# A change to a kernel

A Trainium2 kernel in raw Bass. Each change is traced through the code before it is run; then its result is given, and at the end why.

## The kernel

This version passes the check below. Parts that the changes do not touch are left out, as marked.

~~~python
from contextlib import ExitStack
import numpy as np
import concourse.bass as bass
from concourse import mybir
ALU = mybir.AluOpType
ACT = mybir.ActivationFunctionType
F32 = mybir.dt.float32
F32R = mybir.dt.float32r
F16 = mybir.dt.float16
I32 = mybir.dt.int32
AX_X = mybir.AxisListType.X
P = 128
HEADS, DH = 16, 64
UNITS = 4
HPU = HEADS // UNITS
PPU = HPU // 2
# ... lines 17 to 19 left out
def xattn_ffn_kernel(nc, x, ctx, wq0, wk0, wv0, wo0, bo0, w_gate, w_up, w_down,
                     wq1, wk1, wv1, wo1, bo1, rhs, out):
    B, NQ, D = x.shape
    NK, DC = ctx.shape[1], ctx.shape[2]
    INNER = HEADS * DH
    HID = w_gate.shape[0]
    QT = NQ // P
    KT = D // P
    MT = INNER // P
    HC = HID // P
    HALF = MT // 2
    DCR = DC - P
    TOK = B * NK
    HB = 4
    HG = HB * NK
    GRP = 2 * HG
    NG = TOK // GRP
    SUB = [(0, P), (P, P), (2 * P, HG - 2 * P)]
    VR = (GRP + P - 1) // P
    SUBV = [(t * P, min(P, GRP - t * P)) for t in range(VR)]
# ... lines 40 to 42 left out
    W_UP = 64.0
    Q_DOWN, O_DOWN = DH ** -0.5 / W_UP, 1.0 / W_UP
# ... lines 45 to 48 left out
    with stack:
        def sb(name, shape, dt, where=stack):
            return where.enter_context(nc.sbuf_tensor(name, shape, dt))
# ... lines 52 to 54 left out
        vals_d = [nc.dram_tensor(f"vals_{l}", (2, TOK, INNER), F16).ap() for l in range(2)]
# ... lines 56 to 77 left out
        psum = stack.enter_context(nc.psum_tensor("psum", [P, 8, 512], F32))
        x16 = sb("x16", [P, QT, 2, D], F16)
        xT = [sb(f"xT{i}", [P, QT, 2, KT, P], F16) for i in range(2)]
        kb = [sb(f"kb{g}", [P, 2, 2, HALF, NK], F16) for g in range(2)]
        qT_h = [sb(f"qT_h{i}", [P, PPU, NQ], F16) for i in range(2)]
        qT_l = [sb(f"qT_l{i}", [P, PPU, NQ], F16) for i in range(2)]
        p16 = [sb(f"p16_{i}", [P, QT, 2, HPU, P], F16) for i in range(2)]
        nmr = [sb(f"nmr{i}", [P, QT], F32) for i in (1, 2, 3)]
        SC = psum[:, 0:2, 0:HPU * NK]
        OV = psum[:, 4, :].rearrange("p (a q) -> p a q", q=NQ)
# ... lines 88 to 93 stand in the diff
        raw_16 = raw_f2[:, :].bitcast(F16)
        w16 = [raw_16[:, i * HID:(i + 1) * HID] for i in range(4)]
        r_amax = sb("r_amax", [P, KT], F32, early)
        r_scale = sb("r_scale", [P, KT], F32, early)
# ... lines 98 to 117 stand in the diff
        s_kl = sem("s_kl")
        s_kp = sem("s_kp")
# ... lines 120 to 131 left out
        for l, (wk, wv) in enumerate(((wk0, wv0), (wk1, wv1))):
# ... lines 133 to 161 left out
        s_kv = sem("s_kv")
        s_kvh = sem("s_kvh")
        s_kvf = sem("s_kvf")
        s_sk = [sem(f"s_sk{i}") for i in range(2)]
        s_sv = [sem(f"s_sv{t}") for t in range(VR)]
        HALVES = INNER // 512
        KVL = 2 * MT + VR * HALVES
# ... lines 169 to 174 stand in the diff
                    for m in range(MT):
                        yield l, "k", m, half
                for t in range(VR):
                    for hf in range(HALVES):
                        yield l, "v", t, hf
        def kv_bank(j, kind, a):
            if kind == "k":
                return psum[:, 2 + j % RING, 0:HG]
            return psum[0:SUBV[a][1], 2 + j % RING, 0:512]
# ... lines 184 to 186 left out
        def kv_place(part, kind, a, b):
            if kind == "k":
                return ks[b][:, :, a // HALF, part, a % HALF, :]
            return vs[0:SUBV[a][1], part, a, b * 512:(b + 1) * 512]
# ... lines 191 to 198 left out
        s_q, s_qh, s_ql = sem("s_q"), sem("s_qh"), sem("s_ql")
        s_var = [sem(f"s_var{i}") for i in range(3)]
# ... lines 201 to 206 stand in the diff
        def turned_rows(b, part):
            return xT[home(b)][:, :, part, :, :]
        def batch_of(ap, b):
            return ap[bass.ds(b, 1)].rearrange("o p t d -> (o p) t d")
        def load_keys(sp, g, b, l):
            for a in range(2):
                rows = slice(a * DH, (a + 1) * DH)
                sp.dma_start(kb[g][rows, a].rearrange("p r m k -> p (r m k)"),
                             keys_d[l][rows, b, g].rearrange("p r m k -> p (r m k)")).then_inc(s_kb[g], 16)
        def turn_rows(sp, b, like):
            sp.wait_ge(s_x16l, b)
            if like <= 4:
                after(sp, s_q, UNITS * (like - 1))
            else:
                sp.wait_ge(s_q, UNITS * b)
            sp.dma_start_transpose(xT[home(like)][:, :, :, :, :].rearrange("p t r k q -> p (t r k) q"),
                                   x16[:, :, :, :].rearrange("p t r d -> p (t r d)")).then_inc(s_xd, 16)
        def turn(pe, dst, src):
            for k in range(KT):
                for t in range(QT):
                    last = pe.transpose(dst[:, k, t * P:(t + 1) * P], src[:, t, k * P:(k + 1) * P],
                                        (ident if src.dtype == F32 else ident16)[:, :])
            return last
        def product(pe, o, w, x, halved, **flags):
            if not halved:
                return pe.matmul(o, w, x, **flags)
            for b in range(2):
                last = pe.matmul(o[b * DH:(b + 1) * DH], w[:, b * DH:(b + 1) * DH], x, **flags)
            return last
        def queries(pe, u, l, b, o, halved):
            for a in range(PPU):
                w = slice((u * PPU + a) * P, (u * PPU + a + 1) * P)
                oo = o[:, a, :].rearrange("p (t q) -> p t q", q=P)
                terms = [(ww, part, k) for k in range(KT) for ww, part in
                         ((wq_h[l], 0), (wq_h[l], 1), (wq_l[l], 0))]
                for q, (ww, part, k) in enumerate(terms):
                    last = product(pe, oo, ww[:, k, w], xT[home(b)][:, :, part, k, :], halved, start=(q == 0),
                                   stop=(q == len(terms) - 1))
            last.then_inc(s_q, 1)
        def high(act, dst, src, scale=1.0):
            return act.activation(dst, src, ACT.Copy, scale=scale)
# ... lines 248 to 251 left out
        def cast_rows(act, b):
            act.wait_ge(s_xn, QT * (b + 1))
            after(act, s_xd, 16 * (b - 1))
            high(act, x16[:, :, 0, :], xn).then_inc(s_x16h, 1)
# ... lines 256 to 270 left out
        def shift(dve, k, mv, rs, count):
            dve.wait_ge(s_inv[k], count)
            dve.scalar_tensor_tensor(out=nmr[k][:, :], in0=mv[:, :, 0], scalar=-1.0, in1=rs[:, :],
                                     op0=ALU.mult, op1=ALU.mult).then_inc(s_nmr[k], 1)
        def low_rows(dve, b):
            dve.wait_ge(s_x16h, b)
            low(dve, x16[:, :, 1, :], xn, x16[:, :, 0, :]).then_inc(s_x16l, 1)
        def inverse(pool, k, ve, rs, count):
            pool.wait_ge(s_var[k], count)
            pool.tensor_tensor(rs[:, :], ve[:, :], half_neg[:, :], ALU.pow).then_inc(s_inv[k], 1)
        CONVERT_AT = {(1, 16): 0, (1, 20): 1, (1, 42): 2, (1, 46): 3, (2, 16): 4, (2, 20): 5}
        QO_AT = {(0, 43): 0, (0, 47): 1, (1, 6): 2, (1, 24): 3, (1, 50): 4, (2, 6): 5, (2, 24): 6, (3, 43): 7}
        QO_LOW_AT = {(i, j + 1): k for (i, j), k in QO_AT.items()}
        WEIGHT_AT = {5: 2, 9: 3, 17: 4, 20: 5}
        INTS_FROM = (KVL + 18, KVL + 23, KVT + 18, KVT + 23, KVT + 43, KVT + 48)
        WEIGHTS_AFTER = {(1, 0, 2): 0, (1, 0, 3): 1, (1, 1, 4): 2, (2, 0, 0): 3, (2, 0, 3): 5}
        SPLIT_AT = {(0, 20): 0, (0, 23): 1, (1, 29): 0, (1, 33): 1, (2, 29): 0, (2, 33): 1}
        with nc.Block() as block:
            @block.sync
            def _(sp):
                def load_half(n):
                    for (t0, rows), t in zip(SUB, range(3)):
                        src = ctx_t[n * HG + t0:n * HG + t0 + rows, :]
                        sp.dma_start(cx[n][0:rows, t, 0:DC], src).then_inc(s_cx[n], 16)
                def load_group(g):
                    t1 = (VR - 1) * P
                    src = ctx_t[g * GRP:(g + 1) * GRP, :]
                    sp.dma_start(cg[:, 0:VR - 1, :], src[0:t1, :].rearrange("(t p) c -> p t c", p=P)).then_inc(s_cg, 16)
                    sp.dma_start(cg[0:GRP - t1, VR - 1, :], src[t1:GRP, :]).then_inc(s_cg, 16)
# ... lines 300 to 328 left out
                def store_keys(i, l, half):
                    sp.wait_ge(s_kvf, RING + i * KVT + l * KVL + (half + 1) * MT)
# ... lines 331 to 334 left out
                def store_values(i, l, t):
                    t0, rows = SUBV[t]
                    sp.wait_ge(s_kvf, RING + i * KVT + l * KVL + 2 * MT + (t + 1) * HALVES)
                    for part in range(2):
                        sp.dma_start(vals_d[l][part, i * GRP + t0:i * GRP + t0 + rows, :],
                                     vs[0:rows, part, t, :]).then_inc(s_sv[t], 16)
# ... lines 341 to 368 left out
                for t in range(2, VR):
# ... lines 370 to 374 left out
                load_keys(sp, 1, 0, 0)
                sp.wait_ge(s_xn, QT * 2)
# ... lines 377 to 383 stand in the diff
                for t, value in ((ident, 0.0), (ident16, 0.0), (half_neg, -0.5), (eps, EPS)):
                    pool.memset(t[:, :], value).then_inc(s_z, 1)
# ... lines 386 to 389 left out
                for n in range(2):
                    pool.wait_ge(s_cx[n], 48)
                    for rows, ts in ((P, slice(0, 2)), (SUB[2][1], slice(2, 3))):
                        pool.tensor_copy(cx[n][0:rows, ts, DC:2 * P], cx[n][0:rows, ts, P:DC]).then_inc(s_cxd, 1)
                for done, j in ((0, 6), (3, 7)):
                    _, hi, lo, rows = kv_items[j]
                    pool.wait_ge(s_k[j], 16 * len(kv_items[j][0]))
                    pool.tensor_scalar(kv_raw[j], kv_raw[j], W_UP, None, ALU.mult).then_inc(s_kp, 1)
# ... lines 398 to 400 left out
                    pool.tensor_tensor(lo, kv_raw[j][0:rows, :], hi[0:rows, :], ALU.subtract).then_inc(s_kp, 1)
# ... lines 402 to 419 left out
                def paced(j):
                    pool.wait_ge(s_kvf, RING + j)
# ... lines 422 to 441 left out
            def _(act):
# ... lines 443 to 445 left out
                def split_half(n):
                    at, par = slice(n % 2 * HG, (n % 2 + 1) * HG), n // 2 % 2
                    act.wait_ge(s_ct, 2 * n + 1)
                    act.activation(c0h[par][:, at], psum[:, 0, 0:HG], ACT.Copy).then_inc(s_ch, 1)
# ... lines 450 to 452 left out
                    act.activation(c1[par][0:DCR, at], psum[0:DCR, 1, 0:HG], ACT.Copy).then_inc(s_ch, 1)
# ... lines 454 to 460 left out
                def high_tile(i, j, l, kind, a, b):
                    if kind == "k" and a == 0:
                        after(act, s_sk[b], 16 * (2 * i + l))
                    if kind == "v" and b == 0:
                        after(act, s_sv[a], 32 * (2 * i + l))
                    act.wait_ge(s_kv, i * KVT + j + 1)
                    act.activation(kv_place(0, kind, a, b), kv_source(j, kind, a), ACT.Copy,
                                   scale=O_DOWN).then_inc(s_kvh, 1)
# ... lines 469 to 471 left out
                def qo_high(k):
                    _, hi, lo, scale = qo_items[k]
# ... lines 474 to 480 stand in the diff
                        if i == 0 and j in WEIGHT_AT:
# ... lines 482 to 484 left out
                        if (i, j) in QO_AT:
                            qo_high(QO_AT[i, j])
                        if (i, j) == (NG - 1, 21):
                            act.wait_ge(s_xt, 1)
                            high(act, turned_rows(0, 0),
                                 FIRST.rearrange("p k (t q) -> p t k q", q=P)).then_inc(s_xh, 1)
                        if (i, j) == (NG - 1, 28):
                            act.wait_ge(s_q, 1)
                            high(act, qT_h[0][:, :, :], RG[0], Q_DOWN).then_inc(s_qh, 1)
                        if (i, j) == (NG - 1, 35):
# ... lines 495 to 498 left out
            def _(dve):
                def kv_low(j):
                    _, hi, lo, rows = kv_items[j]
                    dve.wait_ge(s_kh, j + 1)
                    dve.scalar_tensor_tensor(out=lo, in0=kv_raw[j][0:rows, :], scalar=W_UP, in1=hi[0:rows, :],
                                             op0=ALU.mult, op1=ALU.subtract).then_inc(s_kl, 1)
                def split_half(n):
                    at, par = slice(n % 2 * HG, (n % 2 + 1) * HG), n // 2 % 2
                    dve.wait_ge(s_ch, 3 * n + 1)
                    dve.tensor_tensor(c0l[par][:, at], psum[:, 0, 0:HG], c0h[par][:, at],
                                      ALU.subtract).then_inc(s_cl, 1)
                    dve.wait_ge(s_ch, 3 * n + 3)
                    dve.tensor_tensor(c1[par][DCR:P, at], psum[DCR:P, 1, 0:HG], c1t[DCR:P, :],
                                      ALU.subtract).then_inc(s_cl, 1)
                def split_group(g, part):
                    dve.wait_ge(s_cgh, 2 * (g - 1) + part + 1)
# ... lines 515 to 518 left out
                def low_tile(i, j, l, kind, a, b):
                    dve.wait_ge(s_kvh, i * KVT + j + 1)
                    dve.scalar_tensor_tensor(out=kv_place(1, kind, a, b), in0=kv_source(j, kind, a), scalar=O_DOWN,
                                             in1=kv_place(0, kind, a, b), op0=ALU.mult,
                                             op1=ALU.subtract).then_inc(s_kvf, 1)
# ... lines 524 to 526 left out
                def convert(j):
# ... lines 528 to 533 left out
                    if len(turned[j][1]) == KT:
                        o = o.rearrange("p (k t q) -> p k t q", k=KT, q=P)
                        i = i.rearrange("p (t k q) -> p k t q", k=KT, q=P)
                        for k in range(KT):
                            last = dve.tensor_copy(o[:, k], i[:, k])
                    else:
                        last = dve.tensor_copy(o, i)
                    last.then_inc(s_int, 1)
                def qo_low(k):
                    _, hi, lo, scale = qo_items[k]
                    dve.wait_ge(s_wh, k + 1)
                    dve.scalar_tensor_tensor(out=lo, in0=qo_raw[k], scalar=scale,
                                             in1=hi, op0=ALU.mult, op1=ALU.subtract).then_inc(s_wl, 1)
                def scales_of_rhs():
# ... lines 548 to 551 left out
                    dve.tensor_scalar(r_scale[:, :], r_amax[:, :], 1e-12, 1.0 / INT8_MAX, ALU.max,
                                      ALU.mult).then_inc(s_rq, 1)
# ... lines 554 to 557 left out
                    for t in range(KT):
                        dve.tensor_scalar(r_q[:, t, :], rt[:, t, :], r_inv[:, t:t + 1], INT8_MAX, ALU.mult,
                                          ALU.min).then_inc(s_rq, 1)
                def round_rhs():
# ... lines 562 to 564 left out
                    dve.tensor_scalar(r_q, r_q2, MAGIC, None, ALU.subtract).then_inc(s_rq, 1)
                def spread_scale(t):
# ... lines 567 to 570 left out
                    dve.tensor_scalar(r_sp, ident[:, :], 0.0, r_scale[:, t:t + 1], ALU.mult, ALU.add).then_inc(s_rq, 1)
                def place_rhs():
# ... lines 573 to 579 stand in the diff
                        if i == 0 and j in WEIGHT_AT:
                            kv_low(WEIGHT_AT[j])
# ... lines 582 to 605 left out
                        if (i, j) == (3, 18):
                            dve.wait_ge(s_rs, 1)
                            for t in range(QT):
                                dve.tensor_scalar(xn[:, t, :], x_in[:, t, :], mv1[:, t, 0:1], rs1[:, t:t + 1],
                                                  ALU.subtract, ALU.mult).then_inc(s_xn, 1)
# ... lines 611 to 614 left out
                        if (i, j) == (3, 28):
                            dve.wait_ge(s_qh, 1)
                            low_q(dve, 0, RG[0]).then_inc(s_ql, 1)
# ... lines 618 to 626 left out
            def _(pe):
                def turn_half(n):
# ... lines 629 to 631 left out
                    for k in range(2):
                        for (t0, rows), t in zip(SUB, range(3)):
                            last = pe.transpose(psum[:, k, t0:t0 + rows], cx[n % 2][0:rows, t, k * P:(k + 1) * P],
                                                ident[0:rows, 0:rows])
                        last.then_inc(s_ct, 1)
                def first_tiles():
                    h0, l0, h1 = c0h[0][:, 0:HG], c0l[0][:, 0:HG], c1[0][:, 0:HG]
                    for q, (w, r, s_need, need) in enumerate((
# ... lines 640 to 647 left out
                        for j in range(RING):
                            last = pe.matmul(kv_bank(j, "k", j), w[:, j * P:(j + 1) * P], r, start=(q == 0),
                                             stop=(q == 4))
                            if q == 4:
                                last.then_inc(s_kv, 1)
                def tile_product(i, j, l, kind, a, b):
# ... lines 654 to 663 left out
                    pe.wait_ge(s_kvf, i * KVT + j + 1)
                    o = kv_bank(j, kind, a)
                    h0, l0, h1 = c0h[par], c0l[par], c1[par]
                    if kind == "k":
                        w, ts = slice(a * P, (a + 1) * P), slice(b * HG, (b + 1) * HG)
                        terms = [(kf_h[0][l][:, w], h0[:, ts]), (kf_h[0][l][:, w], l0[:, ts]),
                                 (kf_l[0][l][:, w], h0[:, ts]), (kf_h[1][l][:, w], h1[:, ts]),
                                 (kf_l[1][l][:, w], h1[:, ts])]
                    else:
                        w = slice(b * 512, (b + 1) * 512)
                        ts = slice(SUBV[a][0], SUBV[a][0] + SUBV[a][1])
                        terms = [(h0[:, ts], kf_h[2][l][:, w]), (l0[:, ts], kf_h[2][l][:, w]),
                                 (h0[:, ts], kf_l[2][l][:, w]), (h1[:, ts], kf_h[3][l][:, w]),
                                 (h1[:, ts], kf_l[3][l][:, w])]
                    for q, (lhsT, r) in enumerate(terms):
                        last = pe.matmul(o, lhsT, r, start=(q == 0), stop=(q == len(terms) - 1))
                    last.then_inc(s_kv, 1)
                def turn_rhs():
                    pe.wait_ge(s_rr, 16)
                    pe.wait_ge(s_cl, 4)
                    for t in range(KT):
                        for k in range(KT):
                            last = pe.transpose(psum[:, 0, t * D + k * P:t * D + (k + 1) * P],
                                                rhs_raw[:, k * D + t * P:k * D + (t + 1) * P], ident[:, :])
                    last.then_inc(s_rt, 1)
                def turn_back():
                    pe.wait_ge(s_rq, 7)
                    for k in range(KT):
                        for t in range(KT):
                            last = pe.transpose(psum[:, 1, k * D + t * P:k * D + (t + 1) * P],
                                                r_q[:, t, k * P:(k + 1) * P], ident[:, :])
                    last.then_inc(s_rt, 1)
                def turn_scales(t, steps):
                    pe.wait_ge(s_rq, steps)
                    pe.transpose(psum[:, 0, t * P:(t + 1) * P], r_sp, ident[:, :]).then_inc(s_rt, 1)
                pe.sem_inc(s_kvf, RING)
# ... lines 700 to 706 stand in the diff
                            tile_product(i, j, *tile)
                        if i == 0 and j == 3:
# ... lines 709 to 766 left out
        s_pt = [sem(f"s_pt{i}") for i in range(UNITS)]
# ... lines 768 to 777 left out
        mid_rows = mid_d.rearrange("b (t p) d -> b p t d", p=P)
        out_rows = out.rearrange("b (t p) d -> b p t d", p=P)
# ... lines 780 to 785 stand in the diff
        LOW_DVE = (1, 4)
        LOW_POOL = tuple(c for c in range(HC) if c not in LOW_DVE)
        def uses(lay):
            out = []
            for u in range(UNITS):
                if lay[(u + 2) // UNITS] is not None:
# ... lines 792 to 842 left out
        for first, last in LOOPS:
            assert (last - first) % 2 == 0
            assert all(kinds[h] == kinds[first] for h in range(first, last))
        def bodies(eng, body, steps=(2, 2)):
            done = 0
            for (first, last), step in zip(LOOPS, steps):
                for h in range(done, first):
                    body(h, h, *kinds[h])
                with eng.Fori(first, last, step) as h:
                    for i in range(step):
                        body(h + i if i else h, first, *kinds[first])
                done = last
            for h in range(done, NB + 2):
                body(h, h, *kinds[h])
        with nc.Block() as block:
            @block.sync
            def _(sp):
                def load_values(g, at, l):
# ... lines 861 to 866 stand in the diff
                    sp.wait_ge(s_pl, QT * k + t + 1)
                    sp.dma_start_transpose(pT[v][:, :, t * P:(t + 1) * P],
                                           p16[v % 2][:, t, :, :, :].rearrange("p r h k -> p (r h k)")).then_inc(
                                               s_pt[v], 16)
                def turn_second_rows(b):
                    sp.wait_ge(s_x216l, b + 1)
                    after(sp, s_g, HC * b)
                    sp.dma_start_transpose(x2T[:, :, :, :, :].rearrange("p t r k q -> p (t r k) q"),
# ... lines 875 to 888 stand in the diff
                    if lay[-3] == 0:
                        b_mid = h - 3
                    if lay[-2] == 1:
                        b_out = h - 2 - B
                    if lay[-1] is not None:
                        b_res = h - 1 - lay[-1] * B
                    if lay[0] is not None:
                        at_own = (h - lay[0] * B) * NK
                    if lay[2] == 1:
# ... lines 898 to 903 stand in the diff
                            after(sp, s_x1, h - 1)
# ... lines 905 to 907 left out
                        if u == 0 and lay[0] is not None and like > 0:
                            sp.wait_ge(s_s, QT * n)
                            load_keys(sp, 1, h - lay[0] * B, lay[0])
                        if u == 2 and lay[1] is not None:
                            sp.wait_ge(s_s, QT * (n + 2))
                            load_keys(sp, 0, h + 1 - lay[1] * B, lay[1])
                        if turning:
                            turn_probabilities(n + u - 1, (u - 1) % UNITS, 0)
# ... lines 916 to 931 left out
                        if turning:
                            turn_probabilities(n + u - 1, (u - 1) % UNITS, 1)
# ... lines 934 to 941 left out
                        if u == 3 and lay[2] == 0 and like <= 2:
                            turn_rows(sp, h + 2, like + 2)
# ... lines 944 to 949 stand in the diff
                sp.wait_ge(s_ys, 16 * (B + 1))
                sp.wait_ge(s_yo, 16 * B)
            @block.tensor
            def _(pe):
                def scores(k, u, t, k_need, halved):
# ... lines 955 to 959 left out
                    for a in range(PPU):
                        o = SC[:, t, a * 2 * NK:(a + 1) * 2 * NK].rearrange("p (a k) -> p a k", k=NK)
                        ts = slice(t * P, (t + 1) * P)
                        for q, (w, part) in enumerate(((qT_h[i], 0), (qT_h[i], 1), (qT_l[i], 0))):
                            last = product(pe, o, w[:, a, ts], kb[u // 2][:, :, part, u % 2 * PPU + a, :], halved,
                                           start=(q == 0), stop=(q == 2))
                    last.then_inc(s_s, 1)
                def project(k, u, l):
                    pe.wait_ge(s_ol, k + 1)
                    for t in range(QT):
                        for a in range(PPU):
                            ts, m = slice(t * P, (t + 1) * P), u * PPU + a
                            for q, (oo, ww) in enumerate(((oT_h[u % 2], wo_h[l]), (oT_l[u % 2], wo_h[l]),
                                                          (oT_h[u % 2], wo_l[l]))):
                                first = u == 0 and t == 0 and a == 0 and q == 0
                                last = product(pe, OA[:, t, :], oo[:, a, ts], ww[:, m, :], l == 0 or u != 1,
                                               start=first, stop=(u == UNITS - 1 and a == PPU - 1 and q == 2),
                                               skip_group_check=True)
                    if u == UNITS - 1:
                        last.then_inc(s_oa, 1)
                def weigh_values(k, u, v_need, p_need):
# ... lines 981 to 983 left out
                    for a in range(PPU):
                        for q, (part, pp) in enumerate(((0, 0), (0, 1), (1, 0))):
                            for b in range(2):
                                hd = 2 * a + b
                                c = (u % 2 * HPU + hd) * DH
                                last = pe.matmul(OV[b * DH:(b + 1) * DH, a, :], vb[u // 2][:, part, c:c + DH],
                                                 pT[u][0:NK, pp * HPU + hd, :], start=(q == 0), stop=(q == 2))
                    last.then_inc(s_pv, 1)
                def gate_up(c, o):
                    for a, w in ((0, wgT), (1, wuT)):
                        oo = o[:, a, :].rearrange("p (t q) -> p t q", q=P)
                        terms = [(k, part) for k in range(KT) for part in range(2)]
                        for q, (k, part) in enumerate(terms):
                            last = product(pe, oo, w[:, k, c * P:(c + 1) * P], x2T[:, :, part, k, :], True,
                                           start=(q == 0), stop=(q == len(terms) - 1))
                    last.then_inc(s_g, 1)
                def down(t, o):
                    terms = [(c, hh) for c in range(HC) for hh in (hT_h, hT_l)]
                    for q, (c, hh) in enumerate(terms):
                        last = product(pe, o[:, 0, :], hh[:, c, t * P:(t + 1) * P], wdT[:, c, :], True, start=(q == 0),
                                       stop=(q == len(terms) - 1))
                    last.then_inc(s_d, 1)
                def quantised(t, o):
                    for k in range(KT):
# ... lines 1008 to 1013 stand in the diff
                        where, before = plan[use]
                        if before is not None:
                            pe.wait_ge(*released(before[0], h + before[1]))
                        return RG[where]
                    for u in range(UNITS):
                        three, four = lay[(u - 3) // UNITS], lay[-1]
                        if u == 0 and lay[-3] == 0:
                            gate_up(4, bank("gu", 4))
                        if lay[0] is not None:
# ... lines 1023 to 1029 left out
                        if ("q", u) in plan:
# ... lines 1031 to 1034 left out
                            queries(pe, (u + 2) % UNITS, lay[(u + 2) // UNITS], like + (u + 2) // UNITS, bank("q", u), True)
# ... lines 1036 to 1039 left out
                        if lay[0] is not None:
# ... lines 1041 to 1044 left out
                            pe.wait_ge(s_nl, 16 * (h + 2 - B))
                            turn(pe, bank("turned_x", 0), xn).then_inc(s_xt, 1)
# ... lines 1047 to 1052 stand in the diff
                        if four is not None:
                            if u == 0:
# ... lines 1055 to 1057 left out
                            pe.wait_ge(s_qi, h - 1 - B)
                            turn(pe, as_f16(bank("turned_q", 0)), q_i).then_inc(s_qt, 1)
# ... lines 1060 to 1067 stand in the diff
                bodies(pe, body, (1, 2))
            @block.scalar
            def _(act):
                def body(h, like, lay, plan):
                    n = UNITS * h
                    def bank(*use):
                        return RG[plan[use][0]]
# ... lines 1075 to 1080 left out
                    def high_hidden(c, b):
# ... lines 1082 to 1084 left out
                        high(act, hT_h[:, c, :], hf[:, c % 2, :]).then_inc(s_hh, 1)
                    def exponentials(k, i, t):
                        act.wait_ge(s_m, QT * k + t + 1)
                        after(act, s_p, QT * (k - 2) + t + 1)
                        for b in range(HPU):
                            last = act.activation(ex[i][:, t, b, :], SC[:, t, b * NK:(b + 1) * NK], ACT.Exp,
                                                  bias=nmax[i][:, t, b:b + 1], accum_out=den[i][:, t, b:b + 1])
                        last.then_inc(s_e, 1)
                    for u in range(UNITS):
# ... lines 1094 to 1101 left out
                        if u == 3 and lay[-2] == 0:
                            high_hidden(1, h - 2)
# ... lines 1104 to 1109 stand in the diff
                            for t in range(QT):
                                act.activation(q_a[:, t, :], x2[:, t, :], ACT.Copy, scale=linv[:, t:t + 1],
# ... lines 1112 to 1116 left out
                        if lay[(u + 1) // UNITS] is not None:
                            act.wait_ge(s_q, n + u + 2)
                            after(act, s_s, QT * (n + u))
                            high(act, qT_h[(u + 1) % 2][:, :, :], RG[(u + 1) % 2], Q_DOWN).then_inc(s_qh, 1)
                        if u == 1 and lay[1] == 1:
                            act.wait_ge(s_xt, h + 3 - B)
                            high(act, turned_rows(like + 1, 0),
# ... lines 1124 to 1133 left out
                        if u == 0 and lay[-2] == 0:
                            act.wait_ge(s_x2, QT * (h - 1))
                            after(act, s_x2d, 16 * (h - 2))
                            high(act, x216[:, :, 0, :], x2[:, :, :]).then_inc(s_x216h, 1)
# ... lines 1138 to 1159 left out
            def _(dve):
                def body(h, like, lay, plan):
# ... lines 1162 to 1164 left out
                    def sigmoid_gate(c, b):
                        dve.wait_ge(s_th, HC * b + c + 1)
                        dve.scalar_tensor_tensor(out=sg[:, c % 2, :], in0=th[:, c % 2, :], scalar=1.0,
                                                 in1=bank("gu", c)[:, 0, :], op0=ALU.add,
                                                 op1=ALU.mult).then_inc(s_sg, 1)
                    def hidden(c, b):
# ... lines 1171 to 1174 left out
                        elif c >= 2 and c - 2 in LOW_POOL:
                            dve.wait_ge(s_hlp, len(LOW_POOL) * b + LOW_POOL.index(c - 2) + 1)
                        dve.scalar_tensor_tensor(out=hf[:, c % 2, :], in0=o[:, 1, :], scalar=HID_SCALE,
                                                 in1=sg[:, c % 2, :], op0=ALU.mult, op1=ALU.mult).then_inc(s_hf, 1)
# ... lines 1179 to 1181 left out
                    def out_rows(t):
                        dve.wait_ge(s_d, QT * (h - 3) + t + 1)
                        dve.wait_ge(s_yx, h - 2)
                        dve.scalar_tensor_tensor(out=y[:, t, :], in0=bank("down", t)[:, 0, :], scalar=FFN_SCALE,
                                                 in1=y[:, t, :], op0=ALU.mult, op1=ALU.add).then_inc(s_yd, 1)
                    def quantising_scale(g):
                        dve.wait_ge(s_am, g + 1)
                        dve.tensor_scalar(lsc[:, :], (am_n if like == NB + 1 else am)[:, :], 1e-12, 1.0 / INT8_MAX, ALU.max,
                                          ALU.mult).then_inc(s_ls, 1)
# ... lines 1191 to 1199 left out
                    for u in range(UNITS):
# ... lines 1201 to 1220 left out
                        if u == 0 and like == NB + 1:
                            for t in range(QT):
                                dve.tensor_scalar(x2[:, t, :], x1[:, t, :], mv2[:, t, 0:1], None,
                                                  ALU.subtract).then_inc(s_x2, 1)
# ... lines 1225 to 1229 left out
                            dve.tensor_tensor(am_n[:, :], am[:, :], rs2[:, :], ALU.mult).then_inc(s_am, 1)
                            quantising_scale(h - 2 - B)
                            dve.wait_ge(s_li, h - 1 - B)
                            dve.tensor_tensor(step_n[:, :], linv[:, :], rs2[:, :], ALU.mult).then_inc(s_end, 1)
                            dve.wait_ge(s_end, 2)
                            for t in range(QT):
                                dve.tensor_scalar(q_a[:, t, :], x2[:, t, :], step_n[:, t:t + 1], MAGIC, ALU.mult,
# ... lines 1237 to 1239 left out
                        if u == 2 and lay[2] == 0:
                            shift(dve, 0, mv1, rs1, h + 2)
# ... lines 1242 to 1247 stand in the diff
                            sigmoid_gate(5, h - 3)
                        if u == 2 and lay[-2] == 0:
# ... lines 1250 to 1252 left out
                        if lay[(u - 1) // UNITS] is not None:
# ... lines 1254 to 1256 left out
                        if u == 0 and lay[-2] is not None and like <= NB:
# ... lines 1258 to 1260 left out
                        if lay[0] is not None:
# ... lines 1262 to 1264 left out
                        if u == 1 and lay[-2] == 1:
                            dve.wait_ge(s_qa, QT * (h - 1 - B))
                            after(dve, s_qt, h - 2 - B)
                            dve.tensor_scalar(q_i[:, :, :], q_a[:, :, :], MAGIC + INT8_MAX, MAGIC,
                                              ALU.min, ALU.subtract).then_inc(s_qi, 1)
                        if lay[(u + 1) // UNITS] is not None:
                            dve.wait_ge(s_qh, n + u + 2)
                            low_q(dve, (u + 1) % 2, RG[(u + 1) % 2]).then_inc(s_ql, 1)
# ... lines 1273 to 1276 left out
                        if u == 2 and lay[-2] == 1:
                            for t in range(QT):
                                dve.wait_ge(s_a1, QT * (h - 2 - B) + t + 1)
                                dve.scalar_tensor_tensor(out=ya[:, t, :], in0=bank("quant", t)[:, 0, :],
                                                         scalar=lsc[:, t:t + 1], in1=rhs_sb[:, :], op0=ALU.mult,
                                                         op1=ALU.mult).then_inc(s_ya, 1)
                        if u == 1 and lay[1] == 1:
                            dve.wait_ge(s_xh, h + 3 - B)
                            low(dve, turned_rows(like + 1, 1),
                                bank("turned_x", 0).rearrange("p k (t q) -> p t k q", q=P),
                                turned_rows(like + 1, 0)).then_inc(s_xl, 1)
# ... lines 1288 to 1321 left out
                        if u == 3 and lay[-1] is not None:
# ... lines 1323 to 1327 left out
                            dve.scalar_tensor_tensor(out=x1[:, :, :], in0=OA, scalar=O_DOWN, in1=x_res[:, :, :],
                                                     op0=ALU.mult, op1=ALU.add).then_inc(s_x1, 1)
                bodies(dve, body, (1, 2))
            @block.gpsimd
            def _(pool):
                def body(h, like, lay, plan):
                    def low_hidden(c, b):
                        pool.wait_ge(s_hh, HC * b + c + 1)
                        pool.tensor_tensor(hT_l[:, c, :], hf[:, c % 2, :], hT_h[:, c, :],
                                           ALU.subtract).then_inc(s_hlp, 1)
# ... lines 1338 to 1407 left out
~~~

## The check

Each version is built for the chip and then run in the instruction-level simulator with its race detector on. The run must end, and the outputs must be finite and agree with the reference within bounds. A version can fail by a data race, a semaphore race, a deadlock, NaN or inf, wrong values, a read of memory that it has not written, or a refusal by the build. The simulator fills memory that was never written with NaN and refuses most reads of bytes that still belong to an earlier tile.

## Change 1, to the kernel above

~~~diff
--- before.py
+++ after.py
@@ -88,6 +88,10 @@
         OA = psum[:, 5, :].rearrange("p (t d) -> p t d", d=D)
         RG = [psum[:, i, :].rearrange("p (a q) -> p a q", q=NQ) for i in (6, 7, 2, 3)]
         FIRST = psum[:, 0, :].rearrange("p (a q) -> p a q", q=NQ)
+        wv1_h = [sb(f"wv{i}_h1", [P, INNER], F16) for i in range(2)]
+        wv1_l = [sb(f"wv{i}_l1", [P, INNER], F16) for i in range(2)]
+        ct1 = sb("ct1", [P, 3, VR * P], F16)
+        vs = sb("vs", [P, 2, VR, INNER], F16)
         early = ExitStack()
         raw = sb("raw", [P, 2, INNER], F32, early)
         raw_f2 = sb("raw_f", [P, 2 * HID], F32, early)
@@ -98,20 +102,21 @@
         r_inv = sb("r_inv", [P, KT], F32, early)
         r_q, r_q2 = x_in, xn
         r_sp = x_pair[:, 1, 0:P]
-        kf_h = [[sb(f"w{k}{i}_h{l}", [P, INNER], F16, early) for l in range(2)] for k in "kv" for i in range(2)]
-        kf_l = [[sb(f"w{k}{i}_l{l}", [P, INNER], F16, early) for l in range(2)] for k in "kv" for i in range(2)]
+        kf_h = [[sb(f"wk{i}_h{l}", [P, INNER], F16, early) for l in range(2)] for i in range(2)]
+        kf_l = [[sb(f"wk{i}_l{l}", [P, INNER], F16, early) for l in range(2)] for i in range(2)]
+        kf_h += [[sb(f"wv{i}_h0", [P, INNER], F16, early), wv1_h[i]] for i in range(2)]
+        kf_l += [[sb(f"wv{i}_l0", [P, INNER], F16, early), wv1_l[i]] for i in range(2)]
         cx_all = sb("cx", [P, 2 * 3 * 2 * P], F32, early)
         cx = [cx_all[:, i * 6 * P:(i + 1) * 6 * P].rearrange("p (t c) -> p t c", t=3) for i in range(2)]
         cg = cx_all[:, 0:VR * DC].rearrange("p (t c) -> p t c", t=VR)
         cx16 = sb("cx16", [P, 3, VR, P], F16, early)
-        ct = [sb(f"ct{i}", [P, 3, VR * P], F16, early) for i in range(2)]
+        ct = [sb("ct0", [P, 3, VR * P], F16, early), ct1]
         c0h, c0l, c1 = ([ct[i][:, k, :] for i in range(2)] for k in range(3))
         c1t = sb("c1t", [P, HG], F16, early)
         qo_land = sb("qo_land", [P, 2, INNER], F32, early)
         int_land = sb("int_land", [P, 6, HID], I32, early)
         rhs_raw = sb("rhs_raw", [P, KT * D], F32, early)
         ks = [sb(f"ks{i}", [P, HB, 2, 2, HALF, NK], F16, early) for i in range(2)]
-        vs = sb("vs", [P, 2, VR, INNER], F16, early)
         s_z = sem("s_z")
         s_k = [sem(f"s_k{j}") for j in range(8)]
         s_kh = sem("s_kh")
@@ -169,6 +174,13 @@
         KVT = 2 * KVL
         RING = 4
         assert KVT % RING == 0
+        LATE_AT = ((0, 0), (0, 1), (0, 2), (0, 3), (1, 1), (1, 3), (2, 0), (2, 1))
+        LATE = len(LATE_AT)
+        LATE_BASE = NG * KVT - LATE
+        LATE_T = VR - LATE // HALVES
+        def in_first_part(i):
+            tiles = list(kv_tiles())
+            return tiles[:KVT - LATE] if i == NG - 1 else tiles
         def kv_tiles():
             for l in range(2):
                 for half in range(2):
@@ -201,6 +213,7 @@
         s_inv = [sem(f"s_inv{i}") for i in range(3)]
         s_nmr = [sem(f"s_nmr{i}") for i in range(3)]
         s_stgo = [sem(f"s_stgo{i}") for i in range(3)]
+        STORE_LATE = {(0, 3): 1, (1, 1): 2, (2, 1): 3, (2, 3): 4}
         x_src = [x.rearrange("b (t p) d -> b p t d", p=P), mid_d.rearrange("b (t p) d -> b p t d", p=P)]
         def home(b):
             return 1 if b in (1, 3) else 0
@@ -377,7 +390,7 @@
                 load_rows(2)
                 turn_rows(sp, 1, 1)
                 store_keys(i, 1, 1)
-                for t in range(VR - 1):
+                for t in range(LATE_T):
                     store_values(i, 1, t)
             @block.gpsimd
             def _(pool):
@@ -474,7 +487,7 @@
                     act.wait_ge(s_ro[k], 16)
                     act.activation(hi, qo_raw[k], ACT.Copy, scale=scale).then_inc(s_wh, 1)
                 for i in range(NG):
-                    for j, tile in enumerate(kv_tiles()):
+                    for j, tile in enumerate(in_first_part(i)):
                         high_tile(i, j, *tile)
                         if i == 0 and j == 3:
                             split_half(1)
@@ -573,7 +586,7 @@
                     dve.wait_ge(s_rt, 2)
                     dve.tensor_copy(rhs_q[:, :, :], psum[:, 1, :].rearrange("p (t d) -> p t d", d=D)).then_inc(s_rq, 1)
                 for i in range(NG):
-                    for j, tile in enumerate(kv_tiles()):
+                    for j, tile in enumerate(in_first_part(i)):
                         low_tile(i, j, *tile)
                         if i == 0 and j == 3:
                             split_half(1)
@@ -700,7 +713,7 @@
                 pe.wait_ge(s_z, 6)
                 turn_half(0)
                 for i in range(NG):
-                    for j, tile in enumerate(kv_tiles()):
+                    for j, tile in enumerate(in_first_part(i)):
                         if i == 0 and j == 0:
                             first_tiles()
                         if i > 0 or j >= RING:
@@ -780,6 +793,14 @@
         n_rows = nrm_d.rearrange("b (t p) d -> b p t d", p=P)
         def as_f16(bank):
             return bank[:, 0, :].bitcast(F16).rearrange("p (k q) -> p k q", q=NQ)
+        def late_bank(e):
+            return RG[3 - e % 2].rearrange("p a q -> p (a q)")[0:SUBV[LATE_T + e // HALVES][1], :]
+        def late_place(part, e):
+            a, b = LATE_T + e // HALVES, e % HALVES
+            return vs[0:SUBV[a][1], part, a, b * 512:(b + 1) * 512]
+        def late_tile(h, u):
+            at = (h, u - 1) if u > 0 else (h - 1, UNITS - 1)
+            return LATE_AT.index(at) if at in LATE_AT else None
         FAR = range(-3, 4)
         def layers(h):
             return {d: (h + d) // B if 0 <= h + d < NB else None for d in FAR}
@@ -861,6 +882,12 @@
                     src = vals_d[l].rearrange("r k c -> k r c")[bass.ds(at, NK), :,
                                                                g * 2 * HPU * DH:(g + 1) * 2 * HPU * DH]
                     sp.dma_start(vb[g][:, :, :], src).then_inc(s_vb[g], 16)
+                def store_late_values(t):
+                    t0, rows = SUBV[t]
+                    sp.wait_ge(s_kvf, RING + LATE_BASE + (t - LATE_T + 1) * HALVES)
+                    for part in range(2):
+                        sp.dma_start(vals_d[1][part, (NG - 1) * GRP + t0:(NG - 1) * GRP + t0 + rows, :],
+                                     vs[0:rows, part, t, :]).then_inc(s_sv[t], 16)
                 def turn_probabilities(k, v, t):
                     if t == 0:
                         after(sp, s_pv, k - 3)
@@ -875,14 +902,10 @@
                                            x216[:, :, :, :].rearrange("p t r d -> p (t r d)")).then_inc(s_x2d, 16)
                 sp.sem_inc(s_y, 16)
                 sp.sem_inc(s_ys, 16)
-                t0, rows = SUBV[VR - 1]
-                for part in range(2):
-                    sp.dma_start(vals_d[1][part, (NG - 1) * GRP + t0:(NG - 1) * GRP + t0 + rows, :],
-                                 vs[0:rows, part, VR - 1, :]).then_inc(s_sv[VR - 1], 16)
                 for half in range(2):
                     sp.wait_ge(s_sk[half], 16 * 2 * NG)
                 for t in range(VR):
-                    sp.wait_ge(s_sv[t], 16 * 2 * 2 * NG)
+                    sp.wait_ge(s_sv[t], 16 * 2 * (2 * NG - 1))
                 sp.wait_ge(s_bo, 32)
                 def body(h, like, lay, plan):
                     n = UNITS * h
@@ -898,6 +921,9 @@
                         b_far = h + 2 - B
                     if lay[3] == 0:
                         b_first = h + 3
+                    if like == 4:
+                        for t in range(VR):
+                            sp.wait_ge(s_sv[t], 16 * 2 * 2 * NG)
                     for u in range(UNITS):
                         turning = lay[(u - 1) // UNITS] is not None
                         if u == 0 and lay[-1] is not None:
@@ -944,6 +970,8 @@
                         if u == 2 and lay[-3] == 0:
                             sp.wait_ge(s_yd, QT * (h - 2))
                             sp.dma_start(batch_of(mid_rows, b_mid), y[:, :, :]).then_inc(s_y, 16)
+                        if (like, u) in STORE_LATE:
+                            store_late_values(STORE_LATE[like, u])
                 for h in range(NB + 2):
                     body(h, h, *kinds[h])
                 sp.wait_ge(s_y, 16 * (B + 1))
@@ -1008,6 +1036,17 @@
                         last = product(pe, o[:, 0, :], qiT[:, k, t * P:(t + 1) * P], rhs_q[:, k, :], True,
                                        start=(k == 0), stop=(k == KT - 1))
                     last.then_inc(s_a1, 1)
+                def late_values(e):
+                    if e >= 2:
+                        pe.wait_ge(s_kvf, RING + LATE_BASE + e - 1)
+                    t0, rows = SUBV[LATE_T + e // HALVES]
+                    w = slice(e % HALVES * 512, (e % HALVES + 1) * 512)
+                    h0, l0, h1 = (ct1[:, k, t0:t0 + rows] for k in range(3))
+                    terms = [(h0, wv1_h[0][:, w]), (l0, wv1_h[0][:, w]), (h0, wv1_l[0][:, w]),
+                             (h1, wv1_h[1][:, w]), (h1, wv1_l[1][:, w])]
+                    for q, (rw, ww) in enumerate(terms):
+                        last = pe.matmul(late_bank(e), rw, ww, start=(q == 0), stop=(q == len(terms) - 1))
+                    last.then_inc(s_kv, 1)
                 def body(h, like, lay, plan):
                     n = UNITS * h
                     def bank(*use):
@@ -1047,6 +1086,8 @@
                         if u == 2 and lay[-3] == 0:
                             down(1, bank("down", 1))
                         if u == 2 and lay[-2] == 0:
+                            if like == 2:
+                                pe.wait_ge(s_kvf, RING + LATE_BASE + LATE)
                             gate_up(1, bank("gu", 1))
                         if u == 3 and lay[-2] == 0:
                             gate_up(3, bank("gu", 3))
@@ -1060,8 +1101,12 @@
                         if three is not None:
                             weigh_values(n + u - 3, (u - 3) % UNITS, 16 * (h + (u - 3) // UNITS + 1),
                                          32 * (h + (u - 3) // UNITS + 1))
+                        if (like, u) in LATE_AT:
+                            late_values(LATE_AT.index((like, u)))
                         if u == 1 and lay[-2] == 0:
                             pe.wait_ge(s_x2d, 16 * (h - 1))
+                            if like == 2:
+                                pe.wait_ge(s_kvf, RING + LATE_BASE + LATE - 1)
                             gate_up(0, bank("gu", 0))
                 for j in range(NT):
                     pe.wait_ge(s_wd[j], 16 * len(turned[j][1]))
@@ -1104,6 +1149,12 @@
                         if lay[-1] is not None:
                             act.wait_ge(s_pv, n + u - 3)
                             high(act, oT_h[u % 2][:, :, :], OV).then_inc(s_oh, 1)
+                        if late_tile(like, u) is not None:
+                            e = late_tile(like, u)
+                            if e % HALVES == 0:
+                                act.wait_ge(s_sv[LATE_T + e // HALVES], 16 * 2 * (2 * NG - 1))
+                            act.wait_ge(s_kv, LATE_BASE + e + 1)
+                            high(act, late_place(0, e), late_bank(e), O_DOWN).then_inc(s_kvh, 1)
                         if u == 1 and lay[-2] == 1 and like <= NB:
                             act.wait_ge(s_li, h - 1 - B)
                             after(act, s_qi, h - 2 - B)
@@ -1242,6 +1293,12 @@
                         if lay[-1] is not None:
                             dve.wait_ge(s_oh, n + u - 3)
                             low(dve, oT_l[u % 2][:, :, :], OV, oT_h[u % 2][:, :, :]).then_inc(s_ol, 1)
+                        if late_tile(like, u) is not None:
+                            e = late_tile(like, u)
+                            dve.wait_ge(s_kvh, LATE_BASE + e + 1)
+                            dve.scalar_tensor_tensor(out=late_place(1, e), in0=late_bank(e), scalar=O_DOWN,
+                                                     in1=late_place(0, e), op0=ALU.mult,
+                                                     op1=ALU.subtract).then_inc(s_kvf, 1)
                         if u == 1 and lay[-3] == 0:
                             low_hidden(4, h - 3)
                         if u == 1 and lay[-3] == 0:
~~~

### Trace

1. Hunks, in order.
- `wv1_h`, `wv1_l`, `ct1` and `vs` move ahead of `early`, so they outlive it.
- `kf_h`, `kf_l` and `ct` are rebuilt around those tensors; `vs` leaves `early`.
- New constants: `LATE_AT`, `LATE`, `LATE_BASE`, `LATE_T`, `in_first_part`, `STORE_LATE`.
- Block one: sync stores only `range(LATE_T)`; the scalar, vector and tensor loops run over `in_first_part(i)`.
- `late_bank` (banks 3 and 2), `late_place` and `late_tile` are new.
- Block two, sync: `store_late_values`, a lower `s_sv` wait at entry, the full wait at `like == 4`, and late stores.
- Block two, tensor: `late_values` plus two `s_kvf` waits before `gate_up`. Scalar and vector: the high and low halves of late tiles.

2. Constants. `OV` has PPU=2 spans of NQ in 512 columns, so NQ=256 and QT=2; likewise D=256 and KT=2. INNER=1024, MT=8, HALVES=2. NK is not printed, but `STORE_LATE` holds the stores of t=1 to 4, which must end at the last t, VR-1, so VR=5. KVL=16+10=26 and KVT=52. `SPLIT_AT` prepares groups 1 to 3 and the input rows are normalised at `(3, 18)`, next to `(NG - 1, 21)`, so NG=4. LATE=8, LATE_BASE=208-8=200, LATE_T=5-4=1. Group 3 in block one now has j=0..43; the late tiles are j=44..51, which are layer 1 values t=1..4.

3. Are the right operands kept? Group 3 has parity 1, so `ct[1]` is `ct1`. `kf_h[2][1]` is `wv1_h[0]` and `kf_h[3][1]` is `wv1_h[1]`, the same bytes under the same index. The five terms of `late_values` match the value branch of `tile_product`: h0/wv0h, l0/wv0h, h0/wv0l, h1/wv1h, h1/wv1l. This agrees.

4. Space. `vs` is 2*5*1024*2 = 20480 B, the four weights 8192 B and `ct1` 3*640*2 = 3840 B: 32512 B more remains in block two. Block one holds the same set as before. The second-phase allocations are left out, so the total cannot be formed; the freed early region is still roughly 100 KB per partition.

5. Bank reuse. Tile e uses bank 3 for even e and bank 2 for odd e. For e=2 the wait is `s_kvf >= 4+200+1`, the low half of e=0. For e=7 it is 210, which is e=5 finished. At (2,1) `gate_up(0)` waits for 211, e=6 drained from bank 3; at (2,2) `gate_up(1)` waits for 212, e=7 drained from bank 2. The plan that assigns the "gu" banks is left out. The waits fit gu 0 in bank 3 and gu 1 in bank 2.

6. Can those waits be met? Scalar and vector handle e=6 at (2,1) and e=7 at (2,2), in each case after an OV copy whose matmul the tensor engine issued earlier. For e=7 the scalar wait on `s_pv` is 8+2-3=7, supplied by `weigh_values` in (2,1). No cycle appears in the printed lines.

7. Stores. `store_late_values(1)` at (0,3) waits for 4+200+2=206, meaning e=1, which is handled at (0,2). t=2 at (1,1) needs e=3, handled at (1,0). t=3 at (2,1) needs e=5, handled at (2,0). t=4 at (2,3) needs e=7, handled at (2,2). The scalar engine's overwrite of `vs` waits `s_sv >= 224`, all seven earlier pairs. For t=0 the eighth pair may be in flight when sync waits for 224. Could its increments stand in for the seventh pair's? The eighth store follows its low tile, which follows the high tile behind `after(act, s_sv[a], 32 * (2 * i + l))` = 224. The seventh pair has therefore fully landed.

8. First-block waits on `s_kvf`. The maximum is now 4+200=204. `store_keys(3,1,1)` waits 4+156+26+16=202 and `store_values(3,1,0)` waits 204. Both are met.

9. What else hung on the removed iterations j=44..51 of group 3? The loops also carry side work keyed by `(i, j)`. Visible scalar keys at i=3 are 21, 28, 35 and `QO_AT`'s `(3, 43): 7`. The last falls on the final remaining j, so `qo_high(7)` still runs.

10. The vector side uses `QO_LOW_AT = {(i, j + 1): k for (i, j), k in QO_AT.items()}`. The entry for k=7 becomes (3,44). The vector loop is `for j, tile in enumerate(in_first_part(i))`, and for i=3 it ends at j=43. No iteration (3,44) exists any more. The diff changes neither `QO_AT` nor `QO_LOW_AT`, and adds no `qo_low(7)` after the loop. The lookup itself lies in left-out lines, but the table serves only as the loop-keyed schedule of `qo_low`. In the previous version j=44 existed.

11. Consequence. `qo_low(7)` is the write `out=lo` of the last of eight query/output weight items. There are eight items of INNER columns: wq and wo of two layers, two halves each. Item 7 is then most likely the second half of layer 1's `wo_l`, m=4..7. `project` reads it in the term `(oT_h[u % 2], wo_l[l])` with `ww[:, m, :]` for u=2 and 3 in layer 1. Nobody else writes those bytes, so they hold the simulator's NaN fill. The NaN enters OA, then `x1`, then the output.

12. Would it hang first instead? `s_wl` stops at 7. A wait for 8 would block for ever, but no printed line waits on `s_wl` for that value, and the landing buffer needs no later refill after item 7. A hang is possible only through an unseen line.

13. Weighing. The lost low half at (3,44) occurs on every schedule. The late-tile machinery itself holds in banks, counts and stores. The forecast is NaN from the unwritten low weight half in layer 1's output projection. Less likely are the same fault reported as a read of unwritten memory, or a hang on `s_wl`.

Verdict before the run: it produces NaN or inf (chance of passing: 13 in 100).

### Result

The version read memory that it had not written, or went out of bounds.

~~~text
RuntimeError: Attempt to read data for sbuf tensor wo_l1 (id: 17) accessed memory that's uninitialized
~~~

## Trying a fix

Steps 9 to 11 found this fault. The message's `wo_l1` is the layer 1 tensor that step 11 names: the entry of `QO_LOW_AT` for k=7 stays at (3,44), while `in_first_part(3)` ends at j=43. Scheduling `qo_low(7)` at (3,43) restores its missing write.

~~~diff
--- before.py
+++ after.py
@@ -294,5 +294,5 @@
         CONVERT_AT = {(1, 16): 0, (1, 20): 1, (1, 42): 2, (1, 46): 3, (2, 16): 4, (2, 20): 5}
         QO_AT = {(0, 43): 0, (0, 47): 1, (1, 6): 2, (1, 24): 3, (1, 50): 4, (2, 6): 5, (2, 24): 6, (3, 43): 7}
-        QO_LOW_AT = {(i, j + 1): k for (i, j), k in QO_AT.items()}
+        QO_LOW_AT = {(i, min(j + 1, len(in_first_part(i)) - 1)): k for (i, j), k in QO_AT.items()}
         WEIGHT_AT = {5: 2, 9: 3, 17: 4, 20: 5}
         INTS_FROM = (KVL + 18, KVL + 23, KVT + 18, KVT + 23, KVT + 43, KVT + 48)
~~~

The bound moves only k=7, from (3,44) to (3,43); every other key stays, and none collide. `qo_low(7)` waits for `s_wh` at 8, which the scalar engine supplies in its own (3,43) without needing a later vector result in the printed lines. The remaining risk is a left-out load of item 7 that sits behind a later vector step, or a second fault in the late tiles that the stopped run did not reach. Chance of passing: 84 in 100.

The patched version passed the check.

The run confirms that the missing low half was what stopped the kernel, and no second fault showed in the late tiles. The patch, which was not run on a chip, cures the fault by restoring the write. It gives up the one-tile gap between item 7's high and low halves: both now fall at (3,43). Setting that `QO_AT` key to (3,42) may be another place to mend; that was not run, and the lines that load item 7 are left out.

## Why change 1 failed

The rule comes from the code: an action keyed by `(i, j)` runs only if its loop visits that key. Before the change, group 3 ran to j=51, so the derived low key was visited.

On a chip, `project` would add a product with whatever bytes lay in the unwritten half. That is not run.

The trace in hindsight. The cause was right, but the first-ranked outcome was not: the run reported a refused read, which step 13 listed as less likely. Steps 9 and 10 decided it.

Step 11 is false in "The NaN enters OA, then `x1`, then the output": the simulator stopped at the read. Its claim that item 7 is the second half, m=4..7, was a guess; the message confirms the tensor but not the columns. Step 10 rested on left-out lines for the lookup, and both the message and the passing run support it.

No hang came first, which settles step 12's doubt. The patched version keeps the late-tile banks, counts and stores of steps 5 to 8 unchanged.

To carry over. When a change shortens a loop that also runs side work keyed by iteration, check every key against the new last index, including keys derived by an offset such as `j + 1`, and name who else writes the output of any key that drops out.
